# Graph network with edge binning, attention and top-node pooling layers

A Trainium2 kernel in raw Bass, and a series of changes to it. Each change is traced through the code, then its result is given.

A first block sorts edges into groups of `G` slots per node tile: one-hot matmuls on the PE count and rank, DVE compares and scans, and Pool scatters the records to `slots`. A second block runs the layers in `PHASES`; in each, Pool gathers four rows per partition for each group into one of the eight entries of `ring` or `ring_e`, and DVE reduces each group into `acc` or, for attention, into `att_acc` with a running maximum. PE then multiplies the tile's sums by weights, ACT supplies copies, roots and exponentials, and DVE applies biases and norms. `s_landed` reports gathered groups, `s_free` hands entries back to Pool, and `Count` objects pair every counted DVE step with the value that later waits ask for.

## The inputs

The reference program's inputs, by name, type and shape:

~~~text
x: float32 [6250, 128]
src: int32 [106250]
dst: int32 [106250]
edge_attr_128: float32 [106250, 128]
L0_gnn_W: float32 [128, 256]
L0_gnn_b: float32 [128]
L1_gnn_queries: float32 [1]
L1_gnn_W_fwd: float32 [128, 256]
L1_gnn_b_fwd: float32 [128]
L1_gnn_W_back: float32 [128, 256]
L1_gnn_b_back: float32 [128]
L1_gnn_gamma: float32 [128]
L1_gnn_beta: float32 [128]
L2_gnn_W1: float32 [128, 128]
L2_gnn_a1_src: float32 [4, 32]
L2_gnn_a1_dst: float32 [4, 32]
L2_gnn_b1: float32 [128]
L2_gnn_W2: float32 [128, 128]
L2_gnn_a2_src: float32 [4, 32]
L2_gnn_a2_dst: float32 [4, 32]
L2_gnn_b2: float32 [128]
L2_gnn_Wr: float32 [128, 128]
L2_gnn_br: float32 [128]
L3_gnn_ws1: float32 [128, 128]
L3_gnn_wn1: float32 [128, 128]
L3_gnn_b1: float32 [128]
L3_gnn_ws2: float32 [128, 128]
L3_gnn_wn2: float32 [128, 128]
L3_gnn_b2: float32 [128]
L3_gnn_w_score: float32 [128, 1]
L3_gnn_b_score: float32 [1]
L3_gnn_wu1: float32 [128, 128]
L3_gnn_wnu1: float32 [128, 128]
L3_gnn_bu1: float32 [128]
L3_gnn_wu2: float32 [128, 128]
L3_gnn_wnu2: float32 [128, 128]
L3_gnn_bu2: float32 [128]
~~~

## The kernel

This version passes the check below. Parts that the changes do not touch are left out, as marked.

~~~python
from contextlib import ExitStack
import concourse.bass as bass
from concourse import mybir
ALU = mybir.AluOpType
ACT = mybir.ActivationFunctionType
F32 = mybir.dt.float32
BF16 = mybir.dt.bfloat16
I32 = mybir.dt.int32
AX_X = mybir.AxisListType.X
RMAX = bass.bass_isa.ReduceOp.max
P = 128
G = 4
RING = 8
BLOCK = RING * G
QUAD = 4
SEVEN = 7
HB = 16
FILL = 512
LN_EPS = 1e-5
BY_DST, BY_SRC = 0, 1
FAR = -1e30
class Count:
    def __init__(self, sem):
        self.sem, self.base, self.k, self.at, self.per = sem, 0, 0, None, 0
    def loop(self, at, per_turn):
        self.base += self.k
        self.at, self.k, self.per = at, 0, per_turn
    def end(self, trips):
        assert self.k == self.per, (self.k, self.per)
        self.base += trips * self.per
        self.at, self.k = None, 0
    def by(self, ins, n=1):
        self.k += n
        return ins.then_inc(self.sem, n)
    def settle(self, eng, alone=None):
        v = self.base + self.k
        hold(eng, self.sem, v if self.at is None else self.at * self.per + v, alone)
def hold(eng, sem, value, alone):
    eng.wait_ge(sem, value)
    if alone is not None:
        eng.sem_inc(alone, 1)
def bc(ap, axis, shape):
    return ap.unsqueeze(axis).broadcast_to(shape)
def gnn_kernel(nc, a, out, stop_after=None):
    N, D = a["x"].shape
    E = a["src"].shape[0]
    NT = -(-N // (P * SEVEN)) * SEVEN
    NP = NT * P
    HI = NT + 1
    BODY = 2 * QUAD
    TC = -(-E // (P * HB)) * HB
    FULL, REST = divmod(E, TC)
    COLS = -(-(E + NT * G + 2 * BLOCK) // FILL) * FILL + FILL
    DUMMY_NODE, DUMMY_EDGE = NP, 1 << 20
    HEADS, CH = a["L2_gnn_a1_src"].shape
    TOP = max(1, N // 4)
    H_TURNS, J_TURNS, R_TURNS = TC // HB, TC // BODY, NT // SEVEN
    assert D == P and HEADS * CH == D and P * COLS + P * HB < 1 << 24 and E < DUMMY_EDGE
    with ExitStack() as ctx:
        def sb(name, shape, dt=F32):
            return ctx.enter_context(nc.sbuf_tensor(name, shape, dt))
        def psum(name, shape, dt=F32):
            return ctx.enter_context(nc.psum_tensor(name, shape, dt))
        def sem(name):
            return ctx.enter_context(nc.semaphore(name))
        def dram(name, shape, dt=F32):
            return nc.dram_tensor(name, shape, dt).ap()
# ... lines 68 to 78 left out
        zeros_b = sb("zeros_b", [P, P], BF16)
        bank = [psum(f"bank{i}", [P, 512]) for i in range(8)]
        s_const = sem("s_const")
        s_dve = sem("s_dve")
        s_meta = sem("s_meta")
        s_binned = sem("s_binned")
        s_held_dve = sem("s_held_dve")
        s_held_pool = sem("s_held_pool")
        groups = sb("groups", [P, 2, NT], I32)
        first = sb("first", [P, 2, NT], I32)
        total = sb("total", [P, 2, 2], I32)
        by_place = sb("by_place", [P, NT, 4])
        st = Count(s_dve)
        with ExitStack() as binning:
            def sbb(name, shape, dt=F32):
                return binning.enter_context(nc.sbuf_tensor(name, shape, dt))
            def bsem(name):
                return binning.enter_context(nc.semaphore(name))
# ... lines 97 to 194 left out
            def _(pool):
# ... lines 196 to 209 left out
                nc.gpsimd.memset(fill[:, :, 1:2], DUMMY_EDGE)
                pool.wait_ge(s_const, 2)
                for m, op in ((earlier, ALU.is_gt), (earlier_f, ALU.is_gt), (ident_b, ALU.is_equal),
                              (ident, ALU.is_equal)):
                    last = nc.gpsimd.affine_select(out=m[:], in_=ones[:], compare_op=op, fill=0.0, base=0,
                                                   pattern=[[1, P]], channel_multiplier=-1)
                last.then_inc(s_const, 1)
                pool.wait_ge(s_places, 1)
                for t in range(NT):
                    pool.indirect_dma_start(
                        out=nodes_by_place, out_offset=bass.IndirectOffsetOnAxis(ap=place_i[:, t:t + 1], axis=0),
                        in_=node_rows[:, t, :], in_offset=None).then_inc(s_rows_out, 16)
                pool.wait_ge(s_most, 1)
                nc.gpsimd.partition_all_reduce(most_all[:].rearrange("p a b -> p (a b)"),
                                               most[:].rearrange("p a b -> p (a b)"), P, RMAX).then_inc(s_most_all, 1)
                pool.wait_ge(s_fill_done, 1)
                with pool.Fori(0, J_TURNS) as i:
                    for b in range(2):
                        hold(pool, s_record, i * 2 + (b + 1), s_held_pool)
                        for k in range(2):
                            for q in range(QUAD):
                                pool.indirect_dma_start(
                                    out=slots[k],
                                    out_offset=bass.IndirectOffsetOnAxis(ap=slot_no[b][:, k, q:q + 1], axis=0),
                                    in_=record[b][:, k, q, :], in_offset=None).then_inc(s_scatter[b], 16)
                for b in range(2):
                    pool.wait_ge(s_scatter[b], 16 * 2 * QUAD * J_TURNS)
                pool.sem_inc(s_binned, 1)
            @blk.tensor
            def _(pe):
# ... lines 240 to 251 left out
                with pe.Fori(0, R_TURNS) as i:
                    pe.wait_ge(s_bins, i + 1)
                    pe.wait_ge(s_binsum_read, i)
                    for c in range(SEVEN):
                        mm = nc.tensor.matmul(ps_count[:, c:c + 1], is_bin[:, c, :], ones_b[:], start=True, stop=True)
                    mm.then_inc(s_binsum, 1)
                pe.wait_ge(s_bincol, 1)
                nc.tensor.matmul(ps_start, earlier_f[:], bin_count[0][:, NT:NT + 1], start=True,
                                 stop=True).then_inc(s_binsum, 1)
                with pe.Fori(0, R_TURNS) as i:
                    pe.wait_ge(s_bins, i + (R_TURNS + 1))
# ... lines 263 to 271 left out
                    for c in range(SEVEN):
                        nc.tensor.matmul(ps_rank[:, c:c + 1], bin_Tf[:, c, :], bin_base[:, c:c + 1],
                                         start=True, stop=False)
                        mm = nc.tensor.matmul(ps_rank[:, c:c + 1], bin_same[:, c, :], ones_b[:],
                                              start=False, stop=True)
                    mm.then_inc(s_rank, 1)
                pe.wait_ge(s_meta, 2)
                for k in range(2):
# ... lines 280 to 314 left out
            def _(act):
                with act.Fori(0, R_TURNS) as i:
                    act.wait_ge(s_binT, i + 1)
                    act.wait_ge(s_rank, i)
                    nc.scalar.copy(bin_T[:], ps_binT)
                    nc.scalar.copy(bin_Tf[:], ps_binT).then_inc(s_binTc, 1)
# ... lines 321 to 333 left out
            def _(dve):
                V = nc.vector
# ... lines 336 to 345 left out
                with dve.Fori(0, H_TURNS) as i:
                    for k in range(2):
# ... lines 348 to 350 left out
                        V.tensor_tensor(is_hi[k][:], bc(hi[:, k, bass.ds(i * HB, HB)], 2, [P, HB, HI]),
                                        bc(iota_b[:, 0:HI], 1, [P, HB, HI]), ALU.is_equal).then_inc(s_onehot, 1)
                dve.wait_ge(s_hist, 2 * H_TURNS + 2)
                for k in range(2):
# ... lines 355 to 364 left out
                def bins(i, waits):
                    for s, v in waits:
                        dve.wait_ge(s, v)
                    V.tensor_tensor(is_bin[:], bc(bin_f[:, bass.ds(i * SEVEN, SEVEN)], 2, [P, SEVEN, P]),
                                    bc(iota_f[:], 1, [P, SEVEN, P]), ALU.is_equal).then_inc(s_bins, 1)
                with dve.Fori(0, R_TURNS) as i:
                    bins(i, [(s_binsum, i)])
                    hold(dve, s_binsum, i + 1, s_held_dve)
                    V.tensor_copy(bin_count[1][:, bass.ds(i * SEVEN + 1, SEVEN)], ps_count).then_inc(s_binsum_read, 1)
                st.by(V.memset(bin_count[1][:, 0:1], 0.0))
                dve.wait_ge(s_binsum_read, R_TURNS)
                st.settle(dve)
                now, step = 1, 1
                while step < NT + 1:
# ... lines 379 to 383 left out
                if now == 1:
                    st.by(V.tensor_copy(bin_count[0][:], bin_count[1][:]))
                    st.settle(dve)
                dve.sem_inc(s_bincol, 1)
                dve.wait_ge(s_binsum, R_TURNS + 1)
                st.by(V.tensor_copy(bin_base[:, 0:1], ps_start))
                st.settle(dve)
                st.by(V.tensor_scalar(bin_count[1][:], bin_count[0][:], bin_base[:, 0:1], None, ALU.add))
                st.settle(dve)
                with dve.Fori(0, R_TURNS) as i:
                    bins(i, [(s_rank, i)])
                    V.tensor_copy(bin_base[:], bin_count[1][:, bass.ds(i * SEVEN, SEVEN)])
                    dve.wait_ge(s_binE, i + 1)
                    V.tensor_tensor(bin_same[:, 0:4, :], ps_binE[0], bc(earlier_f[:], 1, [P, 4, P]), ALU.mult)
                    V.tensor_tensor(bin_same[:, 4:SEVEN, :], ps_binE[1][:, 0:SEVEN - 4, :],
                                    bc(earlier_f[:], 1, [P, SEVEN - 4, P]), ALU.mult).then_inc(s_binM, 1)
                    hold(dve, s_rank, i + 1, s_held_dve)
                    V.tensor_copy(place_f[:, bass.ds(i * SEVEN, SEVEN)], ps_rank).then_inc(s_binsum_read, 1)
                dve.wait_ge(s_binsum_read, 2 * R_TURNS)
                V.tensor_copy(place_i[:], place_f[:]).then_inc(s_places, 1)
                dve.wait_ge(s_places, 1)
                st.by(V.tensor_scalar(place_x[:], place_i[:], P - 1, None, ALU.bitwise_and))
                st.settle(dve)
# ... lines 407 to 448 left out
                for k in range(2):
                    st.by(V.tensor_tensor(tile_pick[:], bc(place_tile[:], 2, [P, NT, NT]),
                                          bc(iota_f[:, 0:NT], 1, [P, NT, NT]), ALU.is_equal))
                    st.settle(dve)
                    st.by(V.tensor_tensor(tile_pick[:], tile_pick[:], bc(begin[:, k, 0:NT], 1, [P, NT, NT]), ALU.mult))
                    st.settle(dve)
                    st.by(V.tensor_reduce(running[:, k, 0, 0:NT], tile_pick[:], AX_X, ALU.add))
# ... lines 456 to 458 left out
                    st.by(V.scalar_tensor_tensor(running[:, k, 0, 0:NT], running[:, k, 0, 0:NT], float(G),
                                                 count_f[:, k, :], ALU.mult, ALU.add))
                    st.by(V.tensor_copy(running[:, k, 1, 0:NT], place_f[:]))
                    st.by(V.memset(running[0:1, k, 0, NT:HI], float(P * COLS)))
                    st.settle(dve)
                dve.sem_inc(s_meta, 1)
                with dve.Fori(0, J_TURNS) as i:
                    st.loop(i, 2 * 3)
                    for b in range(2):
                        for k in range(2):
                            dve.wait_ge(s_run[k], i * (2 * QUAD) + QUAD * (b + 1))
                            cols = bass.ds(i * BODY + b * QUAD, QUAD)
                            V.tensor_tensor(q_lo[b][k][:], bc(lo[:, k, cols], 2, [P, QUAD, P]),
                                            bc(iota_b[:], 1, [P, QUAD, P]), ALU.is_equal)
                            V.tensor_tensor(q_hi[b][k][:], bc(hi[:, k, cols], 2, [P, QUAD, HI]),
                                            bc(iota_b[:, 0:HI], 1, [P, QUAD, HI]), ALU.is_equal).then_inc(s_quad[k], 1)
                    def masks(b):
                        for k in range(2):
                            dve.wait_ge(s_same[k], i * 2 + (b + 1))
                            dve.wait_ge(s_run[k], i * (2 * QUAD) + QUAD * (b + 2))
                            V.tensor_tensor(same[k][:], ps_same[k], bc(earlier_f[:], 1, [P, QUAD, P]),
                                            ALU.mult).then_inc(s_mask[k], 1)
                    def finish(b):
                        for k in range(2):
                            dve.wait_ge(s_found[k], i * 2 + (b + 1))
                            V.tensor_tensor(picked[:, k], ps_found[k].rearrange("p c (w h) -> p c w h", w=2),
                                            bc(q_hi[b][k][:], 2, [P, QUAD, 2, HI]), ALU.mult).then_inc(s_taken[k], 1)
                        for k in range(2):
                            dve.wait_ge(s_taken[k], i * 2 + (b + 1))
# ... lines 488 to 504 left out
        PHASES = [
# ... lines 506 to 509 left out
        W_ATT = D + 2 * HEADS
        W_HEAD = CH + 1
        tables = {n: dram(f"table_{n}", (NP + 1, W_ATT if n.startswith("att") else D))
                  for n in ("x0", "x1", "att1", "att2", "x3", "pool1", "top", "pool3")}
        X = sb("X", [P, NT, D])
        Y = sb("Y", [P, NT, D])
        H = sb("H", [P, NT, W_ATT])
        to_logit = sb("to_logit", [P, NT, HEADS])
        node_i = sb("node_i", [P, NT], I32)
        col = {n: sb(f"col_{n}", [P, NT]) for n in
               ("has_in", "w_mean", "w_self", "w_count", "w_deg", "real", "score", "chosen", "t0", "t1")}
        ring = sb("ring", [P, RING, G, W_ATT])
        ring_e = sb("ring_e", [P, RING, G, D])
        zeros = sb("zeros", [P, D])
        idx = [sb(f"idx{b}", [P, BLOCK // 2, 2], I32) for b in range(2)]
        empty_row = sb("empty_row", [1, W_ATT])
        MATS = {n: sb(f"w_{n}", [P, D * w]) for n, w in (
            ("mean_self", 1), ("mean_neigh", 1), ("fwd_node", 1), ("fwd_edge", 1), ("back_node", 1),
            ("back_edge", 1), ("att1", 2), ("att2", 1), ("s1", 1), ("n1", 1), ("s2", 1), ("n2", 1),
            ("us1", 1), ("un1", 1), ("us2", 1), ("un2", 1))}
        ROWS = {n: sb(f"r_{n}", [P, D]) for n in (
# ... lines 531 to 591 left out
        PRODUCTS = {
# ... lines 593 to 596 left out
        SCORE_BITS, NODE_BITS = 30, 13
        SEARCH = SCORE_BITS + 1 + NODE_BITS
        N_LOADS = 17 + 13 + 1 + 4
        ACT_STEPS = {"mean": "csw", "rel_nodes_in": "c", "rel_edges_in": "c", "rel_nodes_out": "c",
                     "rel_edges_out": "csscw", "att1": "cw", "att2": "sw", "pool1": "cw", "pool2": "c",
                     "pool3": "cw", "pool4": "cs"}
        STORES = {"mean": ("x1", X, D), "rel_edges_out": ("att1", H, W_ATT), "att1": ("att2", H, W_ATT),
# ... lines 604 to 612 left out
        STEPS = {"mean": 10, "rel_nodes_in": 3, "rel_edges_in": 3, "rel_nodes_out": 3, "rel_edges_out": 28,
                 "att1": 14, "att2": 12, "pool1": 5, "pool2": 7, "pool3": 5, "pool4": 9}
        if stop_after:
            PHASES = PHASES[:[p[0] for p in PHASES].index(stop_after) + 1]
# ... lines 617 to 625 left out
        def before(p):
            ks = [k for _, _, k in PHASES[:p]]
            return ks.count(BY_DST), ks.count(BY_SRC)
        def sizes(eng):
            return [eng.value_load(total[0:1, k, 0:1], min_val=2 * RING, max_val=(COLS - FILL) // G) for k in range(2)]
        def groups_before(eng, n, p, only=None):
            ks = [k for name, _, k in PHASES[:p] if only is None or name.startswith("att") == only]
            return eng.snap(n[0] * ks.count(BY_DST) + n[1] * ks.count(BY_SRC))
        blk = ctx.enter_context(nc.Block())
        @blk.sync
        def _(sp):
# ... lines 637 to 668 left out
            for p, (name, _, k) in enumerate(PHASES):
                base = groups_before(sp, n, p)
                table = slots[k][0:P * COLS, :].rearrange("(p c) w -> p c w", p=P)
                def load(turn, b):
                    sp.dma_start(idx[b][:], table[:, bass.ds(turn * BLOCK + b * (BLOCK // 2), BLOCK // 2), :]
                                 ).then_inc(s_idx[b], 16)
                def report(turn, b):
                    for j in range(b * RING // 2, (b + 1) * RING // 2):
                        sp.wait_ge(s_ring[j], (base + turn * RING) * (16 * G // RING) + 16 * G)
                        sp.sem_inc(s_landed, 1)
                load(0, 0)
# ... lines 680 to 692 left out
        def _(pool):
            nc.gpsimd.memset(empty_row[:], 0.0).then_inc(s_dummy, 1)
            pool.wait_ge(s_dummy, 1)
            nc.gpsimd.memset(empty_row[:, HEADS * W_HEAD:], FAR).then_inc(s_dummy, 1)
            pool.wait_ge(s_ready, 1)
            for t in range(NT):
                pool.indirect_dma_start(
                    out=X[:, t, :], out_offset=None, in_=a["x"],
                    in_offset=bass.IndirectOffsetOnAxis(ap=node_i[:, t:t + 1], axis=0),
                    bounds_check=N - 1, oob_is_err=False).then_inc(s_x, 16)
            n = sizes(pool)
            for p, (name, source, k) in enumerate(PHASES):
                base = groups_before(pool, n, p)
                turns_before = pool.snap(base // RING)
                if source != "edges":
                    pool.wait_ge(s_stored, stored_by[source])
                with pool.Fori(0, n[k] // RING) as i:
                    for j in range(RING):
                        b, c = divmod(j * G, BLOCK // 2)
                        if c == 0:
                            hold(pool, s_idx[b], (turns_before + i) * 16 + 16, s_held_pool)
                        hold(pool, s_free, (base + i * RING) + (j + 1), s_held_pool)
                        for g in range(G):
                            if source == "edges":
                                pool.indirect_dma_start(
                                    out=ring_e[:, j, g, :], out_offset=None, in_=a["edge_attr_128"],
                                    in_offset=bass.IndirectOffsetOnAxis(ap=idx[b][:, c + g, 1:2], axis=0),
                                    bounds_check=E - 1, oob_is_err=False).then_inc(s_ring[j], 16)
                            else:
                                w = tables[source].shape[1]
                                pool.indirect_dma_start(
                                    out=ring[:, j, g, 0:w], out_offset=None, in_=tables[source],
                                    in_offset=bass.IndirectOffsetOnAxis(ap=idx[b][:, c + g, 0:1], axis=0),
                                    ).then_inc(s_ring[j], 16)
            if not stop_after:
                pool.wait_ge(s_last, 1)
                for t in range(NT):
                    pool.indirect_dma_start(
                        out=out, out_offset=bass.IndirectOffsetOnAxis(ap=node_i[:, t:t + 1], axis=0),
                        in_=X[:, t, :], in_offset=None, bounds_check=N - 1, oob_is_err=False).then_inc(s_out, 16)
                pool.wait_ge(s_out, 16 * NT)
        @blk.tensor
        def _(pe):
            pe.wait_ge(s_load, 16 * N_LOADS)
            done = 0
            for name, _, _ in PHASES:
                per = len(PRODUCTS[name])
                if per:
                    with pe.Fori(0, NT) as t:
                        for i, mats in enumerate(PRODUCTS[name]):
                            pe.wait_ge(s_in, t * per + (done + i + 1))
                            for j in range(len(mats)):
                                mm = nc.tensor.transpose(ps_tr[:, j, :], ins[:, j, :], ident[:])
                            mm.then_inc(s_tr, 1)
                            pe.wait_ge(s_lhs, t * per + (done + i + 1))
                            for j, m in enumerate(mats):
                                w = MATS[m].shape[1]
                                mm = nc.tensor.matmul(ps_prod[:, 0:w], lhs[:, j, :], MATS[m][:],
                                                      start=(j == 0), stop=(j == len(mats) - 1))
                            mm.then_inc(s_prod, 1)
                    done += per * NT
                if name == "pool2":
# ... lines 755 to 758 left out
        def _(act):
            copies, roots, writes = 0, 0, 0
            n = sizes(act)
            for p, (name, _, k) in enumerate(PHASES):
                steps = ACT_STEPS[name]
                nc_, ns_, nw_ = steps.count("c"), steps.count("s"), steps.count("w")
                with act.Fori(0, NT) as t:
                    if name.startswith("att"):
# ... lines 767 to 770 left out
                        with act.Fori(0, mine) as g:
                            act.wait_ge(s_shift, at + g + 1)
                            nc.scalar.activation(probs[:], shifted[:], ACT.Exp).then_inc(s_probs, 1)
                    ci, si = 0, 0
# ... lines 775 to 795 left out
        def _(dve):
            V = nc.vector
            used = {"in": 0, "var": 0}
            st.by(V.tensor_copy(node_i[:], by_place[:, :, 2]))
            st.by(V.memset(X[:], 0.0))
            st.by(V.memset(eps[:], LN_EPS))
            st.by(V.memset(ring_e[:], 0.0))
            st.by(V.memset(zeros[:], 0.0))
            st.by(V.memset(H[:], 1.0))
            st.settle(dve)
            dve.sem_inc(s_ready, 1)
            dve.sem_inc(s_free, RING)
            din, dout, node = (by_place[:, :, j] for j in range(3))
            st.by(V.tensor_scalar(col["has_in"][:], din, 0.0, None, ALU.is_gt))
# ... lines 810 to 825 left out
            for p, (name, source, k) in enumerate(PHASES):
# ... lines 827 to 830 left out
                per_in, per_var = len(PRODUCTS[name]), ACT_STEPS[name].count("s")
                seen = {"in": 0, "var": 0}
                loop_steps = STEPS[name]
                with dve.Fori(0, NT) as t:
                    st.loop(t, loop_steps)
                    at = bass.ds(t, 1)
                    def tile(state, w=D):
                        return state[:, at, 0:w].rearrange("p a w -> p (a w)")
                    def one(c):
                        return col[c][:, at]
                    def product():
                        seen["in"] += 1
                        st.settle(dve)
                        dve.sem_inc(s_in, 1)
                        hold(dve, s_prod, t * per_in + (used["in"] + seen["in"]), s_held_dve)
                    def norm(dst, src):
                        seen["var"] += 1
                        st.by(V.bn_stats(stats[:], src))
                        st.settle(dve, s_held_dve)
                        st.by(V.bn_aggr(mean_var[:], stats[:]))
                        st.settle(dve)
                        dve.sem_inc(s_var, 1)
                        dve.wait_ge(s_std, t * per_var + (used["var"] + seen["var"]))
                        st.by(V.reciprocal(rstd[:], std[:]))
                        st.settle(dve)
                        st.by(V.tensor_scalar(dst, src, mean_var[:, 0:1], rstd[:], ALU.subtract, ALU.mult))
                        st.settle(dve, s_held_dve)
                    def logits_of(i):
                        feats = H[:, at, 0:HEADS * W_HEAD].rearrange("p a (h c) -> p (a h) c", h=HEADS)[:, :, 0:CH]
                        for j in range(2):
                            st.by(V.tensor_tensor(both[:, j, :].rearrange("p (h c) -> p h c", h=HEADS), feats,
                                                  att_rows[i][:, j, :].rearrange("p (h c) -> p h c", h=HEADS), ALU.mult))
                        st.settle(dve, s_held_dve)
                        st.by(V.tensor_reduce(H[:, at, HEADS * W_HEAD:].rearrange("p a h -> p (a h)"),
                                              both[:, 0, :].rearrange("p (h c) -> p h c", h=HEADS), AX_X, ALU.add))
                        st.by(V.tensor_reduce(to_logit[:, at, :].rearrange("p a h -> p (a h)"),
                                              both[:, 1, :].rearrange("p (h c) -> p h c", h=HEADS), AX_X, ALU.add))
                    def heads(ap):
                        return ap.rearrange("p (h c) -> p h c", h=HEADS)
                    if att:
                        st.by(V.tensor_copy(tile_logit[:], to_logit[:, at, :].rearrange("p a h -> p (a h)")))
                        st.by(V.tensor_copy(att_acc[:], tile(H, HEADS * W_HEAD)))
                        st.by(V.tensor_copy(peak[:], H[:, at, HEADS * W_HEAD:].rearrange("p a h -> p (a h)")))
                        st.settle(dve)
                        st.by(V.tensor_tensor(peak[:], peak[:], tile_logit[:], ALU.add))
                        st.settle(dve)
                        st.by(V.scalar_tensor_tensor(logits[:, G, :], peak[:], 0.2, peak[:], ALU.mult, ALU.max))
                        st.settle(dve)
                    else:
                        st.by(V.memset(acc[:], 0.0))
                        st.settle(dve)
                    mine = dve.value_load(groups[0:1, k, at], min_val=1, max_val=COLS)
                    start = dve.value_load(first[0:1, k, at], min_val=0, max_val=COLS)
                    arrived = dve.snap(base + start)
                    steps_at = dve.snap(mine_before + start)
                    with dve.Fori(0, mine) as g:
                        inner = Count(s_att if att else s_sum)
                        inner.loop(steps_at + g, 7 if att else 2)
                        hold(dve, s_landed, arrived + g + 1, None if att else s_held_dve)
                        entry = bass.ds((arrived + g) & (RING - 1), 1)
                        if att:
                            rows = ring[:, entry, :, :].rearrange("p a g w -> p (a g) w")
                            inner.by(V.tensor_tensor(raw[:], rows[:, :, HEADS * W_HEAD:],
                                                     bc(tile_logit[:], 1, [P, G, HEADS]), ALU.add))
                            inner.settle(dve)
                            inner.by(V.scalar_tensor_tensor(logits[:, 0:G, :], raw[:], 0.2, raw[:], ALU.mult, ALU.max))
                            inner.settle(dve)
                            inner.by(V.tensor_reduce(peak[:], logits[:].rearrange("p g h -> p h g"), AX_X, ALU.max))
                            inner.settle(dve)
                            V.tensor_tensor(shifted[:], logits[:], bc(peak[:], 1, [P, G + 1, HEADS]),
                                            ALU.subtract).then_inc(s_shift, 1)
                            dve.wait_ge(s_probs, steps_at + g + 1)
                            inner.by(V.tensor_copy(logits[:, G, :], peak[:]))
                            inner.by(V.tensor_tensor(
                                weighted[:, 0:G, :].rearrange("p g (h c) -> p g h c", h=HEADS),
                                rows[:, :, 0:HEADS * W_HEAD].rearrange("p g (h c) -> p g h c", h=HEADS),
                                bc(probs[:, 0:G, :], 3, [P, G, HEADS, W_HEAD]), ALU.mult))
                            inner.by(V.tensor_tensor(heads(weighted[:, G, :]), heads(att_acc[:]),
                                                     bc(probs[:, G, :], 2, [P, HEADS, W_HEAD]), ALU.mult))
                            inner.settle(dve)
                            dve.sem_inc(s_free, 1)
                            inner.by(V.tensor_reduce(att_acc[:], weighted[:].rearrange("p g f -> p f g"), AX_X, ALU.add))
                            inner.settle(dve)
                        else:
                            data = ring_e if source == "edges" else ring
                            rows = data[:, entry, :, 0:D].rearrange("p a g w -> p (a g) w")
                            inner.by(V.tensor_reduce(part[:], rows.rearrange("p g w -> p w g"), AX_X, ALU.add))
                            inner.settle(dve, s_held_dve if source == "edges" else None)
                            if source == "edges":
                                V.tensor_copy(rows, bc(zeros[:], 1, [P, G, D])).then_inc(s_free, 1)
                            else:
                                dve.sem_inc(s_free, 1)
                            inner.by(V.tensor_tensor(acc[:], acc[:], part[:], ALU.add))
                            inner.settle(dve)
                        assert inner.k == inner.per, inner.k
                    if name == "mean":
                        st.by(V.tensor_copy(ins[:, 0, :], tile(X)))
                        st.by(V.tensor_scalar(y[:], tile(X), one("w_self"), None, ALU.mult))
                        st.settle(dve)
                        st.by(V.scalar_tensor_tensor(ins[:, 1, :], acc[:], one("w_mean"), y[:], ALU.mult, ALU.add))
# ... lines 931 to 997 left out
                    else:
                        state = {"pool1": X, "pool2": H, "pool3": H, "pool4": Y}[name]
                        st.by(V.tensor_copy(ins[:, 0, :], tile(state)))
                        st.by(V.tensor_scalar(ins[:, 1, :], acc[:], one("w_deg"), None, ALU.mult))
                        product()
                        bias = ROWS[{"pool1": "b_s1", "pool2": "b_s2", "pool3": "b_us1", "pool4": "b_us2"}[name]]
                        st.by(V.tensor_tensor(y[:], ps_prod[:, 0:D], bias[:], ALU.add))
                        st.settle(dve)
                        if name in ("pool1", "pool3"):
                            st.by(V.tensor_scalar(tile(H if name == "pool1" else Y), y[:], 0.0, None, ALU.max))
                            st.settle(dve)
                            dve.sem_inc(s_tile, 1)
                        elif name == "pool2":
                            st.by(V.tensor_tensor(z[:], y[:], ROWS["w_score"][:], ALU.mult))
                            st.by(V.tensor_copy(tile(Y), y[:]))
                            st.settle(dve, s_held_dve)
                            st.by(V.tensor_reduce(one("score"), z[:], AX_X, ALU.add))
                            st.settle(dve)
                        else:
                            st.by(V.tensor_tensor(y[:], y[:], tile(X), ALU.add))
                            st.settle(dve)
                            norm(tile(X), y[:])
                used["in"] += NT * per_in
                used["var"] += NT * per_var
                st.end(NT)
                if name == "pool2":
# ... lines 1024 to 1058 left out
                    def above():
                        st.by(V.tensor_scalar(t0, score, cand[:].bitcast(F32), None, ALU.is_ge))
                        st.settle(dve)
                    def ties_before():
                        st.by(V.tensor_copy(cand_f[:], cand[:]))
                        st.settle(dve)
                        st.by(V.tensor_scalar(t0, node, cand_f[:], None, ALU.is_lt))
                        st.settle(dve)
                        st.by(V.tensor_tensor(t0, t0, t1, ALU.mult))
                        st.settle(dve)
# ... lines 1069 to 1093 left out
_OUTS = [((6250, 128), "float32")]
def laid_out(inputs):
    arrays = {n: v for n, v in inputs.items() if n not in ("L1_gnn_queries",)}
    for new, old in (("W0T", "L0_gnn_W"), ("WfT", "L1_gnn_W_fwd"), ("WbT", "L1_gnn_W_back")):
        arrays[new] = arrays.pop(old).T
    return arrays
def kernel(**inputs):
# ... lines 1101 to 1106 left out
    for name, v in laid_out(inputs).items():
        v = _np.ascontiguousarray(v)
        arrays[name] = v
        args[name] = nc.dram_tensor(name, v.shape, _mybir.dt.from_np(v.dtype), kind="ExternalInput").ap()
    (shape, dtype), = _OUTS
    out = nc.dram_tensor("out_x", shape, _mybir.dt.from_np(_np.dtype(dtype)), kind="ExternalOutput").ap()
# ... lines 1113 to 1116 left out
~~~

## The check

Each version is built for the chip and then run in the instruction-level simulator with its race detector on. The run must end, and the outputs must be finite and agree with the reference within bounds. A version can fail by a data race (a PSUM bank conflict among them), a semaphore race, a deadlock, NaN or inf, wrong values, a read of memory that it has not written, or a refusal by the build. The simulator fills memory that was never written with NaN and refuses most reads of bytes that still belong to an earlier tile.

## Change 1, to the kernel above

~~~diff
--- before.py
+++ after.py
@@ -800,7 +800,6 @@
             st.by(V.memset(X[:], 0.0))
             st.by(V.memset(eps[:], LN_EPS))
             st.by(V.memset(ring_e[:], 0.0))
-            st.by(V.memset(zeros[:], 0.0))
             st.by(V.memset(H[:], 1.0))
             st.settle(dve)
             dve.sem_inc(s_ready, 1)
@@ -842,7 +841,7 @@
                         seen["in"] += 1
                         st.settle(dve)
                         dve.sem_inc(s_in, 1)
-                        hold(dve, s_prod, t * per_in + (used["in"] + seen["in"]), s_held_dve)
+                        dve.wait_ge(s_prod, t * per_in + (used["in"] + seen["in"]))
                     def norm(dst, src):
                         seen["var"] += 1
                         st.by(V.bn_stats(stats[:], src))
@@ -854,13 +853,13 @@
                         st.by(V.reciprocal(rstd[:], std[:]))
                         st.settle(dve)
                         st.by(V.tensor_scalar(dst, src, mean_var[:, 0:1], rstd[:], ALU.subtract, ALU.mult))
-                        st.settle(dve, s_held_dve)
+                        st.settle(dve)
                     def logits_of(i):
                         feats = H[:, at, 0:HEADS * W_HEAD].rearrange("p a (h c) -> p (a h) c", h=HEADS)[:, :, 0:CH]
                         for j in range(2):
                             st.by(V.tensor_tensor(both[:, j, :].rearrange("p (h c) -> p h c", h=HEADS), feats,
                                                   att_rows[i][:, j, :].rearrange("p (h c) -> p h c", h=HEADS), ALU.mult))
-                        st.settle(dve, s_held_dve)
+                        st.settle(dve)
                         st.by(V.tensor_reduce(H[:, at, HEADS * W_HEAD:].rearrange("p a h -> p (a h)"),
                                               both[:, 0, :].rearrange("p (h c) -> p h c", h=HEADS), AX_X, ALU.add))
                         st.by(V.tensor_reduce(to_logit[:, at, :].rearrange("p a h -> p (a h)"),
@@ -886,7 +885,7 @@
                     with dve.Fori(0, mine) as g:
                         inner = Count(s_att if att else s_sum)
                         inner.loop(steps_at + g, 7 if att else 2)
-                        hold(dve, s_landed, arrived + g + 1, None if att else s_held_dve)
+                        dve.wait_ge(s_landed, arrived + g + 1)
                         entry = bass.ds((arrived + g) & (RING - 1), 1)
                         if att:
                             rows = ring[:, entry, :, :].rearrange("p a g w -> p (a g) w")
@@ -917,7 +916,7 @@
                             inner.by(V.tensor_reduce(part[:], rows.rearrange("p g w -> p w g"), AX_X, ALU.add))
                             inner.settle(dve, s_held_dve if source == "edges" else None)
                             if source == "edges":
-                                V.tensor_copy(rows, bc(zeros[:], 1, [P, G, D])).then_inc(s_free, 1)
+                                V.memset(rows, 0.0).then_inc(s_free, 1)
                             else:
                                 dve.sem_inc(s_free, 1)
                             inner.by(V.tensor_tensor(acc[:], acc[:], part[:], ALU.add))
@@ -1008,9 +1007,9 @@
                             st.settle(dve)
                             dve.sem_inc(s_tile, 1)
                         elif name == "pool2":
+                            st.by(V.tensor_copy(tile(Y), y[:]))
                             st.by(V.tensor_tensor(z[:], y[:], ROWS["w_score"][:], ALU.mult))
-                            st.by(V.tensor_copy(tile(Y), y[:]))
-                            st.settle(dve, s_held_dve)
+                            st.settle(dve)
                             st.by(V.tensor_reduce(one("score"), z[:], AX_X, ALU.add))
                             st.settle(dve)
                         else:
~~~

The change clears used `ring_e` rows with a memset instead of a copy from `zeros`, drops the fill of `zeros` and several `s_held_dve` increments, and swaps two writes in `pool2`. Two things are to be checked: whether each entry is wholly zeroed, after `part` has read it, before `s_free` lets a gather refill it, and whether every wait that loses its increment still orders the accesses after it.

`rows` is `data[:, entry, :, 0:D]` of `ring_e`, a `[P, RING, G, D]` buffer, so `V.memset(rows, 0.0)` writes 4 × 128 fp32 per partition, the whole entry. The reduction into `part` is counted on `s_sum`, and the settle after it asks for 2 × (`steps_at + g`) + 1, which includes it. `.then_inc(s_free, 1)` sits on the memset; the Trainium skill's page "PSUM — Partial Sum Buffer" states that engine-attached increments fire on completion. Pool was given `RING` = 8 and asks for `(base + i * RING) + (j + 1)`, so the ninth group of an edge phase needs that phase's first clearing finished.

`hold` calls `eng.wait_ge(sem, value)` before it adds to `alone`, which no printed line waits on, so the plain waits keep semaphore and value: `s_prod` precedes the read of `ps_prod`, `s_landed` that of `rows`, `st` that of `both`. In `pool2` the swapped writes both read `y` and fill `z` and `tile(Y)`; the settle asks for both before `z` is reduced. Dropping the fill of `zeros` lowers `st`'s increments and waits by one together, and the copy that read it is replaced.

Verdict: it passes the check.

Result: the version passed the check.

## Change 2, on top of change 1

~~~diff
--- before.py
+++ after.py
@@ -32,13 +32,9 @@
     def by(self, ins, n=1):
         self.k += n
         return ins.then_inc(self.sem, n)
-    def settle(self, eng, alone=None):
+    def settle(self, eng):
         v = self.base + self.k
-        hold(eng, self.sem, v if self.at is None else self.at * self.per + v, alone)
-def hold(eng, sem, value, alone):
-    eng.wait_ge(sem, value)
-    if alone is not None:
-        eng.sem_inc(alone, 1)
+        eng.wait_ge(self.sem, v if self.at is None else self.at * self.per + v)
 def bc(ap, axis, shape):
     return ap.unsqueeze(axis).broadcast_to(shape)
 def gnn_kernel(nc, a, out, stop_after=None):
@@ -82,8 +78,6 @@
         s_dve = sem("s_dve")
         s_meta = sem("s_meta")
         s_binned = sem("s_binned")
-        s_held_dve = sem("s_held_dve")
-        s_held_pool = sem("s_held_pool")
         groups = sb("groups", [P, 2, NT], I32)
         first = sb("first", [P, 2, NT], I32)
         total = sb("total", [P, 2, 2], I32)
@@ -225,7 +219,7 @@
                 pool.wait_ge(s_fill_done, 1)
                 with pool.Fori(0, J_TURNS) as i:
                     for b in range(2):
-                        hold(pool, s_record, i * 2 + (b + 1), s_held_pool)
+                        pool.wait_ge(s_record, i * 2 + (b + 1))
                         for k in range(2):
                             for q in range(QUAD):
                                 pool.indirect_dma_start(
@@ -369,7 +363,7 @@
                                     bc(iota_f[:], 1, [P, SEVEN, P]), ALU.is_equal).then_inc(s_bins, 1)
                 with dve.Fori(0, R_TURNS) as i:
                     bins(i, [(s_binsum, i)])
-                    hold(dve, s_binsum, i + 1, s_held_dve)
+                    dve.wait_ge(s_binsum, i + 1)
                     V.tensor_copy(bin_count[1][:, bass.ds(i * SEVEN + 1, SEVEN)], ps_count).then_inc(s_binsum_read, 1)
                 st.by(V.memset(bin_count[1][:, 0:1], 0.0))
                 dve.wait_ge(s_binsum_read, R_TURNS)
@@ -397,7 +391,7 @@
                     V.tensor_tensor(bin_same[:, 0:4, :], ps_binE[0], bc(earlier_f[:], 1, [P, 4, P]), ALU.mult)
                     V.tensor_tensor(bin_same[:, 4:SEVEN, :], ps_binE[1][:, 0:SEVEN - 4, :],
                                     bc(earlier_f[:], 1, [P, SEVEN - 4, P]), ALU.mult).then_inc(s_binM, 1)
-                    hold(dve, s_rank, i + 1, s_held_dve)
+                    dve.wait_ge(s_rank, i + 1)
                     V.tensor_copy(place_f[:, bass.ds(i * SEVEN, SEVEN)], ps_rank).then_inc(s_binsum_read, 1)
                 dve.wait_ge(s_binsum_read, 2 * R_TURNS)
                 V.tensor_copy(place_i[:], place_f[:]).then_inc(s_places, 1)
@@ -462,6 +456,7 @@
                     st.by(V.memset(running[0:1, k, 0, NT:HI], float(P * COLS)))
                     st.settle(dve)
                 dve.sem_inc(s_meta, 1)
+                st.loop(None, 0)
                 with dve.Fori(0, J_TURNS) as i:
                     st.loop(i, 2 * 3)
                     for b in range(2):
@@ -520,7 +515,6 @@
                ("has_in", "w_mean", "w_self", "w_count", "w_deg", "real", "score", "chosen", "t0", "t1")}
         ring = sb("ring", [P, RING, G, W_ATT])
         ring_e = sb("ring_e", [P, RING, G, D])
-        zeros = sb("zeros", [P, D])
         idx = [sb(f"idx{b}", [P, BLOCK // 2, 2], I32) for b in range(2)]
         empty_row = sb("empty_row", [1, W_ATT])
         MATS = {n: sb(f"w_{n}", [P, D * w]) for n, w in (
@@ -710,8 +704,8 @@
                     for j in range(RING):
                         b, c = divmod(j * G, BLOCK // 2)
                         if c == 0:
-                            hold(pool, s_idx[b], (turns_before + i) * 16 + 16, s_held_pool)
-                        hold(pool, s_free, (base + i * RING) + (j + 1), s_held_pool)
+                            pool.wait_ge(s_idx[b], (turns_before + i) * 16 + 16)
+                        pool.wait_ge(s_free, (base + i * RING) + (j + 1))
                         for g in range(G):
                             if source == "edges":
                                 pool.indirect_dma_start(
@@ -845,7 +839,7 @@
                     def norm(dst, src):
                         seen["var"] += 1
                         st.by(V.bn_stats(stats[:], src))
-                        st.settle(dve, s_held_dve)
+                        st.settle(dve)
                         st.by(V.bn_aggr(mean_var[:], stats[:]))
                         st.settle(dve)
                         dve.sem_inc(s_var, 1)
@@ -914,7 +908,7 @@
                             data = ring_e if source == "edges" else ring
                             rows = data[:, entry, :, 0:D].rearrange("p a g w -> p (a g) w")
                             inner.by(V.tensor_reduce(part[:], rows.rearrange("p g w -> p w g"), AX_X, ALU.add))
-                            inner.settle(dve, s_held_dve if source == "edges" else None)
+                            inner.settle(dve)
                             if source == "edges":
                                 V.memset(rows, 0.0).then_inc(s_free, 1)
                             else:
~~~

The change removes `hold`, the `alone` argument, both `s_held` semaphores and the `zeros` buffer, leaving plain waits, and calls `st.loop(None, 0)` before the `J_TURNS` loop. Two things are to be checked: whether the extra `st.loop` call leaves the values that `st` waits for equal to the increments of `s_dve`, and whether the plain waits on `s_idx` and `s_free` still order the gathers after them.

`loop` runs `self.base += self.k` and then sets `k` to 0. With b and c for `base` and `k` at the new line, `st.loop(None, 0)` leaves b + c and 0; `st.loop(i, 2 * 3)` then adds 0 and sets `per` to 6. A settle inside the loop waits for b + c + 6i + k. The second call alone would add c itself and reach the same number, and no counted step stands between the two calls.

`hold` was `eng.wait_ge(sem, value)` followed by an increment of `alone`; the first stays with the same value. From `b, c = divmod(j * G, BLOCK // 2)`, `c` is 0 at `j` = 0 and 4, where Pool passes `s_idx[b]` and then `s_free`; at the other six it passes `s_free`. Each `load` of `idx[b]` adds 16, so `(turns_before + i) * 16 + 16` names this turn's complete load. The waits stand on the queue that issues the gathers, so each gather starts with its index columns landed and its entry handed back.

Verdict: it passes the check.

Result: the version passed the check.

## Change 3, to the kernel above

~~~diff
--- before.py
+++ after.py
@@ -886,7 +886,7 @@
                     with dve.Fori(0, mine) as g:
                         inner = Count(s_att if att else s_sum)
                         inner.loop(steps_at + g, 7 if att else 2)
-                        hold(dve, s_landed, arrived + g + 1, None if att else s_held_dve)
+                        dve.wait_ge(s_landed, arrived + g + 1)
                         entry = bass.ds((arrived + g) & (RING - 1), 1)
                         if att:
                             rows = ring[:, entry, :, :].rearrange("p a g w -> p (a g) w")
@@ -899,8 +899,8 @@
                             inner.settle(dve)
                             V.tensor_tensor(shifted[:], logits[:], bc(peak[:], 1, [P, G + 1, HEADS]),
                                             ALU.subtract).then_inc(s_shift, 1)
+                            inner.by(V.tensor_copy(logits[:, G, :], peak[:]))
                             dve.wait_ge(s_probs, steps_at + g + 1)
-                            inner.by(V.tensor_copy(logits[:, G, :], peak[:]))
                             inner.by(V.tensor_tensor(
                                 weighted[:, 0:G, :].rearrange("p g (h c) -> p g h c", h=HEADS),
                                 rows[:, :, 0:HEADS * W_HEAD].rearrange("p g (h c) -> p g h c", h=HEADS),
~~~

The change makes the `s_landed` wait a plain one in every phase and issues the copy of `peak` into `logits[:, G, :]` before the `s_probs` wait. Two things are to be checked: whether the plain `s_landed` wait still orders the gathered rows before the reduction into `part`, and whether the subtraction into `shifted` is ordered to finish reading `logits` before the copy writes there.

SP raises `s_landed` once per group, after waiting on `s_ring[j]` for 8 × (`base + turn * RING`) + 64, the last 64 being four gathers of 16 counts. DVE asks for `arrived + g + 1`. `hold` called `eng.wait_ge(sem, value)` first and incremented `alone` only afterwards, and in attention phases `alone` was already `None`. The plain wait keeps semaphore and value, so the reduction into `part` still follows the landed rows.

In attention phases the subtraction into `shifted` reads `logits[:]`, rows 0 to `G`, and signals `s_shift` when it completes. The wait ahead of it, 7 × (`steps_at + g`) + 3, covers three steps: `raw`, `logits[:, 0:G, :]` and `peak`. The wait on `s_probs` is what proves the subtraction done, because ACT's `Exp` waits for `s_shift` before it raises `s_probs`. The copy of `peak` now precedes that wait, directly behind the subtraction. DVE thus issues a write to row `G` of `logits` while the instruction reading that row is covered by no wait: two accesses to the same `HEADS` values of each partition, unordered.

Verdict: it fails with a data race.

Result: the version failed with a data race.

~~~text
RaceCondition: Single-core race (core 0)
WRITE(logits) without proper synchronization with prior op READ(logits) which is DVE instruction #8144, but this WRITE is only synchronized with DVE instructions through #8143.
Prior Instruction I-5324 : DVE TensorTensor wait:S[s_att]>=R[DVE_tmp_5321] out=[dt.float32@shifted_set:[[20, 128], [1, 20]]] in=[dt.float32@logits_set:[[20, 128], [1, 20]], dt.float32@peak_set:[[4, 128], [0, 5], [1, 4]]] op=AluOpType.subtract  update:S[s_shift]++1
Current Instruction I-5325 : DVE TensorCopy out=[dt.float32@logits_set+16:[[20, 128], [1, 4]]] in=[dt.float32@peak_set:[[4, 128], [1, 4]]]  update:S[s_att]++1
~~~

## Change 4, to the kernel above

~~~diff
--- before.py
+++ after.py
@@ -917,7 +917,7 @@
                             inner.by(V.tensor_reduce(part[:], rows.rearrange("p g w -> p w g"), AX_X, ALU.add))
                             inner.settle(dve, s_held_dve if source == "edges" else None)
                             if source == "edges":
-                                V.tensor_copy(rows, bc(zeros[:], 1, [P, G, D])).then_inc(s_free, 1)
+                                V.memset(rows, 0.0).then_inc(s_free, 1)
                             else:
                                 dve.sem_inc(s_free, 1)
                             inner.by(V.tensor_tensor(acc[:], acc[:], part[:], ALU.add))
~~~

The change clears a used `ring_e` entry with a memset to 0.0 where it was overwritten by a broadcast copy of `zeros`. Two things are to be checked: whether the memset covers exactly the rows of `entry` that a later gather may leave unwritten, and whether it starts only after the reduction into `part` has read them and raises `s_free` only once they are zero.

`rows` is `data[:, entry, :, 0:D]` with `data` being `ring_e`, declared `[P, RING, G, D]`: 4 × 128 fp32 on each of 128 partitions, the same view that the reduction reads. Pool gathers into `ring_e[:, j, g, :]` for `g` = 0 to 3 with `bounds_check=E - 1, oob_is_err=False`. `DUMMY_EDGE` = 1 << 20 lies above `E - 1`, so a partition with that index keeps its old row. Any of the four rows may be skipped this way, and the memset zeroes all four on every partition.

The reduction is the first of two steps on `s_sum`; the settle after it waits for 2 × (`steps_at + g`) + 1, and the memset stands behind that wait on the DVE queue. It carries `.then_inc(s_free, 1)`, as the copy did, so the count rises once the zeros are written. Pool begins with `RING` = 8 and asks for `(base + i * RING) + (j + 1)`: the ninth group needs one return, that of the entry it refills. The first eight edge groups find `ring_e` zeroed by its own memset before `s_ready`.

Verdict: it passes the check.

Result: the version passed the check.
